# A change to a kernel

A Trainium2 kernel in raw Bass for eight cores. Each change is traced through the code before it is run; then its result is given, and at the end why.

## The inputs

From the reference program:

~~~python
kernel_name = 'mk_seq_postln_d2_jaxref_r8_e6acd0'
~~~

The reference program's inputs, by name, type and shape, before any split over the cores:

~~~text
L0_attn_x: float32 [16, 256, 256]
L0_attn_Wqkv: float32 [768, 256]
L0_attn_Wproj: float32 [256, 256]
L0_ffn_gate_w: float32 [704, 256]
L0_ffn_up_w: float32 [704, 256]
L0_ffn_down_w: float32 [256, 704]
L0_ffn_gate_s: float32 [704]
L0_ffn_up_s: float32 [704]
L0_ffn_down_s: float32 [256]
L1_attn_W_qkv: float32 [8192, 256]
L1_attn_W_z: float32 [4096, 256]
L1_attn_W_a: float32 [32, 256]
L1_attn_W_b: float32 [32, 256]
L1_attn_conv_w: float32 [8192, 1, 4]
L1_attn_A_log: float32 [32]
L1_attn_dt_bias: float32 [32]
L1_attn_norm_w: float32 [128]
L1_attn_W_out: float32 [256, 4096]
L1_ffn_gate_W_packed: int32 [2048, 128]
L1_ffn_gate_scales: float32 [2048, 8]
L1_ffn_up_W_packed: int32 [2048, 128]
L1_ffn_up_scales: float32 [2048, 8]
L1_ffn_down_W_packed: int32 [256, 1024]
L1_ffn_down_scales: float32 [256, 64]
~~~

## The kernel

This version passes the check below. Parts that the changes do not touch are left out, as marked.

~~~python
from contextlib import ExitStack
import concourse.bass as bass
from concourse import mybir
P = 128
F32 = mybir.dt.float32
F32R = mybir.dt.float32r
F16 = mybir.dt.float16
F8 = mybir.dt.float8e4
I32 = mybir.dt.int32
U8 = mybir.dt.uint8
SIGNS = 0x80808080 - (1 << 32)
ALU = mybir.AluOpType
ACT = mybir.ActivationFunctionType
AX = mybir.AxisListType
# ... lines 15 to 70 stand in the diff
    with ExitStack() as ctx:
        def sb(name, shape, dt=F32):
            return ctx.enter_context(nc.sbuf_tensor("sa_" + name, shape, dt))
        bank = ctx.enter_context(nc.psum_tensor("sa_banks", [P, 8, 512], F32))
        w = sb("w_qkv", [P, 2, 768])
        wp = sb("w_proj", [P, 2, 256])
        qz = sb("q_parity", [P, NB, 2, 2, 256])
        kz = sb("k_parity", [P, NB, 2, 2, 256])
        row_of = sb("own_rows", [P, 2])
        minus_of = sb("minus_rows", [P, 2])
        V = sb("v_rows", [P, NB, 2, H, 32])
        S = sb("scores", [P, 4, 384])
        MX = sb("neg_max", [P, NB, 2, 2, 2, P])
        ET = sb("exps", [P, ETS, 2, 512])
        OT = sb("out_sums", [P, 2, 256])
# ... lines 86 to 92 stand in the diff
        s = {k: nc.alloc_semaphore("sa_s_" + k) for k in names}
        ctx.callback(nc.all_engine_barrier)
        ctx.callback(nc.clear_and_free_semaphores, list(s.values()))
        block = ctx.enter_context(nc.Block())
        SUMS, ROWS = 6, 7
        def heads(n):
            b, u = divmod(n, H // 2)
            return b, u // 4, u // 2 % 2, (2 * (u % 2), 2 * (u % 2) + 1)
        def steps(score, turn, weigh, out_turn, out_project, turn_rows, low_rows):
# ... lines 102 to 108 left out
            for j in range(UNITS - LEAD, UNITS + 4):
# ... lines 110 to 114 left out
                elif j == 16:
                    turn_rows(0)
# ... lines 117 to 119 left out
            out_project(1)
            turn_rows(1)
            low_rows(1)
        order = []
        steps(*(lambda i, what=what: order.append((what, i)) for what in "score turn weigh out_turn out_project turn_rows low_rows".split()))
        order = [(what, i) for what, i in order if what != "low_rows" and (what != "weigh" or i < UNITS)]
# ... lines 126 to 131 stand in the diff
                return s["k_kept"], 1
            done = {"score": s["maxed"], "turn": s["biased"], "weigh": s["exps"], "out_turn": s["aoT"], "out_project": s["res"], "turn_rows": norm.s_low}
            return done[order[k][0]], order[k][1] + 1
        @block.sync
        def _(sp):
            sp.dma_start(w[:, :, 0:512], w_qkv[:, :, 0:512]).then_inc(s["qk_loaded"], 16)
            sp.dma_start(XT[:, :, 0:256], xT[:, :, 0:256]).then_inc(s["qk_loaded"], 16)
            for dst, src in constants:
                sp.dma_start(dst, src).then_inc(s["constants"], 16)
            sp.dma_start(w[:, :, 512:768], w_qkv[:, :, 512:768]).then_inc(s["rest_loaded"], 16)
            sp.dma_start(XT[:, :, 256:512], xT[:, :, 256:512]).then_inc(s["rest_loaded"], 16)
            for k in range(unpack.n):
                unpack.sync_load(sp, k)
            sp.dma_start(wp[:, :, :], w_proj).then_inc(s["w_proj"], 16)
            for dst, src in later:
                sp.dma_start(dst, src).then_inc(s_later, 16)
            sp.wait_ge(s_later, 16 * len(later))
        @block.gpsimd
        def _(pool):
            g = nc.gpsimd
            def weigh(j):
                if j < UNITS:
                    pool.wait_ge(s["exps"], j + 1)
                    blocks = ET[:, j % ETS, :, :].rearrange("p i (c r t) -> p (i c) r t", c=2, r=2)[:, :, 0, :]
                    g.affine_select(blocks, blocks, [[0, 4], [1, P]], ALU.is_ge, 0.0, base=0, channel_multiplier=-1).then_inc(s["masked"], 1)
                if j in (1, 3, 5):
# ... lines 158 to 163 stand in the diff
            g.memset(V[:, :, :, :, :], 0.0).then_inc(s["cleared"], 1)
            pool.wait_ge(s["cleared"], 1)
            g.memset(V[:, :, :, :, 16:17], 1.0).then_inc(s["cleared"], 1)
            steps(nothing, nothing, weigh, nothing, out_project, nothing, nothing)
        @block.tensor
        def _(pe):
            t = nc.tensor
            def project(b, k, name, at):
                for ct in range(2):
                    for kk in range(2):
# ... lines 174 to 182 left out
            def score(n):
                b, ct, e, pair = heads(n)
                at = banks("score", n)
                pe.wait_ge(*before("score", n))
# ... lines 187 to 189 left out
                for lo, hi in ((0, P), (P, 256)):
                    for i, j in enumerate(pair):
                        rows = slice(32 * j, 32 * j + 32)
# ... lines 193 to 207 left out
            def turn(k):
# ... lines 209 to 211 left out
                pe.wait_ge(*before("turn", k))
# ... lines 213 to 216 left out
                last.then_inc(s["turned"], 1)
            def cross(n):
                b, ct, e, pair = heads(n)
                at = banks("weigh", n)
                pe.wait_ge(s["biased"], n // 4 + 1)
                pe.wait_ge(*before("weigh", n))
                for k, lo, width in ((0, 0, 256), (1, 256, P)):
                    for i, j in enumerate(pair):
                        rows = slice(32 * j, 32 * j + 32)
# ... lines 226 to 239 left out
            def turn_sums(g):
# ... lines 241 to 247 left out
                last.then_inc(s["rows_turned"], 1)
# ... lines 249 to 255 left out
            def out_turn(b):
                at = banks("out_turn", b)[0]
                pe.wait_ge(s["ao"], 4 * b + 4)
                pe.wait_ge(*before("out_turn", b))
                for ct in range(2):
                    for qt in range(2):
                        o = ct * 256 + qt * P
                        last = t.transpose(bank[:, at, o:o + P], ao[:, qt, ct * P:ct * P + P], c["ident"][:, :])
                last.then_inc(s["ao_turned"], 1)
            def out_project(b):
                at = banks("out_project", b)[0]
                pe.wait_ge(s["aoT"], b + 1)
                pe.wait_ge(*before("out_project", b))
                pe.wait_ge(s["w_proj"], 16)
                for qt in range(2):
                    for ct in range(2):
                        last = t.matmul(bank[:, at, qt * 256:qt * 256 + 256], aoT[:, ct, qt * P:qt * P + P], wp[:, ct, :], start=ct == 0, stop=ct == 1)
# ... lines 273 to 279 stand in the diff
            project(0, 0, "q_done", SUMS)
            project(0, 1, "k_done", ROWS)
            pe.wait_ge(s["constants"], 16 * len(constants))
            steps(score, turn, weigh, out_turn, out_project, turn_rows, low_rows)
        @block.scalar
        def _(act):
            a = nc.scalar
            a.preload_act_table(ACT.Exp)
            def keep_q(b):
                act.wait_ge(s["q_done"], b + 1)
                for e in range(2):
                    a.activation(qz[:, b, :, e, :], bank[:, SUMS, :].rearrange("p (k t) -> p k t", k=2), ACT.Copy, scale=c["parity"][:, e:e + 1]).then_inc(s["q_kept"], 1)
# ... lines 292 to 296 left out
            def keep_v(b, at):
# ... lines 298 to 300 left out
                a.activation(V[:, b, :, :, 0:16], bank[:, at, :].rearrange("p (k h d) -> p k h d", k=2, d=16), ACT.Copy).then_inc(s["v_kept"], 1)
# ... lines 302 to 311 left out
            def weigh(j):
# ... lines 313 to 318 left out
                if j % 2 and 3 <= j <= UNITS + 1:
                    g = (j - 3) // 2
                    act.wait_ge(s["summed"], g + 1)
                    if g >= 2:
                        act.wait_ge(s["rows_turned"], g - 1)
                    a.activation(OT[:, g % 2, :], bank[:, SUMS, 0:256], ACT.Copy).then_inc(s["sums_kept"], 1)
            def out_turn(b):
                act.wait_ge(s["ao_turned"], b + 1)
                if b:
# ... lines 328 to 334 stand in the diff
            keep_q(0)
            steps(score, nothing, weigh, out_turn, nothing, turn_rows, nothing)
        @block.vector
        def _(dve):
            v = nc.vector
            def score(n):
                b, ct, e, pair = heads(n)
                at = banks("score", n)
# ... lines 343 to 351 left out
            def turn(k):
                b, ct = divmod(k, 2)
                dve.wait_ge(s["turned"], k + 1)
                rows = qz[:, b, ct, :, :]
                v.tensor_tensor(rows, bank[:, banks("turn", k)[0], :].rearrange("p (e t) -> p e t", e=2), rows, ALU.add).then_inc(s["biased"], 1)
            def weigh(j):
                if j % 2 and 5 <= j <= UNITS + 3:
                    g = (j - 5) // 2
                    b, ct, e, _ = heads(2 * g)
                    rows = bank[:, ROWS, 0:256].rearrange("p (t j c) -> p t j c", t=2, j=4)
                    dve.wait_ge(s["rows_turned"], g + 1)
                    v.reciprocal(rsum[:, g % 2, :, :], rows[:, :, :, 16]).then_inc(s["rsum"], 1)
# ... lines 364 to 366 left out
                    v.tensor_tensor(ao[:, :, :].rearrange("p t (c j e d) -> p c e t j d", c=2, j=4, e=2)[:, ct, e, :, :, :], rows[:, :, :, 0:16],
                                    rsum[:, g % 2, :, :].unsqueeze(3).to_broadcast([P, 2, 4, 16]), ALU.mult).then_inc(s["ao"], 1)
# ... lines 369 to 371 left out
            def out_project(b):
                if b == 0:
                    dve.wait_ge(s_later, 16 * len(later))
                dve.wait_ge(s["projected"], b + 1)
                rows = X[:, b * 2:b * 2 + 2, :]
                v.tensor_tensor(rows, bank[:, banks("out_project", b)[0], :].rearrange("p (t e) -> p t e", t=2), rows, ALU.add).then_inc(s["res"], 1)
                dve.wait_ge(s["res"], b + 1)
                norm.vector_stats(nc, dve, X, b)
                norm.vector_var(nc, dve, b)
# ... lines 381 to 387 stand in the diff
            v.memset(c["eps6"][:, :], 1e-6)
            v.memset(c["mhalf"][:, :], -0.5)
            dve.wait_ge(s["constants"], 16 * len(constants))
            v.tensor_scalar(row_of[:, :], c["parity"][:, :], -4.0, None, ALU.mult)
            v.tensor_scalar(minus_of[:, :], c["parity"][:, :], 4.0, None, ALU.mult).then_inc(s["parities"], 1)
            v.tensor_copy(c["ident16"][:, :], c["ident"][:, :])
            dve.wait_ge(s["k_done"], 1)
            dve.wait_ge(s["parities"], 1)
            for e in range(2):
                v.tensor_scalar(kz[:, 0, :, e, :], bank[:, ROWS, :].rearrange("p (k t) -> p k t", k=2), row_of[:, e:e + 1], minus_of[:, 1 - e:2 - e],
# ... lines 398 to 404 stand in the diff
    first_col = [sum(sizes[:i]) for i in range(IT)]
    with ExitStack() as ctx:
        def sb(what, shape, dt=F32):
            return ctx.enter_context(nc.sbuf_tensor(f"{name}_{what}", shape, dt))
        bank = ctx.enter_context(nc.psum_tensor(name + "_banks", [P, 8, 512], F32))
        gact = sb("gate_act", [P, 2, 512])
        h = sb("inter", [P, 2, 512])
# ... lines 412 to 426 stand in the diff
        def stored(i):
            o, m = first_col[i], sizes[i]
            if scaled_by is None:
                return wgu[:, :, :, o:o + m].rearrange("p a k n -> p (a k) n"), wd[0:m, i, :]
            return wgu[:, :, :, o:o + m], wd[:, i % 2, i // 2 * 256:i // 2 * 256 + 256]
        def whole(i):
            return stored(i) if scaled_by is None else (guw[:, i % 2, :, :], dnw[:, i % 2, :])
        def rest_of_weights(engine, nc_engine, i):
            m = sizes[i]
            engine.wait_ge(s["w_high"], i + 1)
            if i >= RING:
                engine.wait_ge(s["down"], i - RING + 1)
            gu, dn = whole(i)
            nc_engine.tensor_tensor(wL[:, i % RING, :, 0:m], gu, wH[:, i % RING, :, 0:m], ALU.subtract)
            nc_engine.tensor_tensor(dL[0:m, i % RING, :], dn, dH[0:m, i % RING, :], ALU.subtract).then_inc(s["w_low"], 1)
        @block.gpsimd
        def _(pool):
            g = nc.gpsimd
            for i in range(IT):
# ... lines 446 to 449 left out
                else:
                    if i == 0:
                        pool.wait_ge(s_scales, 16 * 24)
                    if i >= 2:
                        pool.wait_ge(s["w_low"], i - 1)
                    gu, dn = stored(i)
                    o = first_col[i]
                    by = scales[:, 0:2, o:o + P].unsqueeze(2).to_broadcast([P, 2, 2, P])
                    g.tensor_tensor(guw[:, i % 2, :, :].rearrange("p (a k) n -> p a k n", a=2), gu, by, ALU.mult)
                    g.tensor_tensor(dnw[:, i % 2, :], dn, scales[:, 2, i // 2 * 256:i // 2 * 256 + 256], ALU.mult).then_inc(s["w_scaled"], 1)
                    if i == 0:
                        before.gpsimd_rstd(nc, pool, c["mhalf"], 0)
            if ahead is not None:
# ... lines 463 to 469 stand in the diff
                for k in range(2):
                    sp.wait_ge(norm.s_xn, 2 * k + 2)
                    sp.dma_start(out[:, 2 * k:2 * k + 2, :], X[:, 2 * k:2 * k + 2, :]).then_inc(s_stored, 16)
                sp.wait_ge(s_stored, 32)
        @block.tensor
        def _(pe):
            t = nc.tensor
            def down(i):
                m = sizes[i]
                pe.wait_ge(s["h_low"], i + 1)
                for tt in range(4):
                    for k, (a, b) in enumerate(((hH, dH), (hH, dL), (hL, dH))):
                        last = t.matmul(bank[:, 4 + tt, 0:256], a[0:m, i % HRING, tt * P:tt * P + P], b[0:m, i % RING, :],
                                        start=i == 0 and k == 0, stop=i == IT - 1 and k == 2)
                    if i == IT - 1 and tt % 2:
                        last.then_inc(s["down_half"], 1)
                if i < IT - 1:
# ... lines 487 to 493 stand in the diff
                    if i >= 2:
                        pe.wait_ge(s[free], i - 1)
                        if m < P:
                            pe.sem_inc(s["passed"], 1)
                    n = 0
                    for w, x in ((wH, XH), (wH, XL), (wL, XH)) if before is None else ((wH, XH), (wL, XH), (wH, XL)):
                        if w is wL:
                            pe.wait_ge(s["w_low"], i + 1)
                        elif x is XL and before is not None:
                            pe.wait_ge(before.s_low, 1)
                        for kk in range(2):
                            last = t.matmul(bank[0:m, b + i % 2, :], w[:, i % RING, 2 * a + kk, 0:m], x[:, kk, :], start=n == 0, stop=n == 5)
                            n += 1
                    last.then_inc(s[what], 1)
                if i >= LAG:
                    down(i - LAG)
# ... lines 510 to 516 stand in the diff
            def split(i):
                m = sizes[i]
                gu, dn = whole(i)
                if scaled_by is not None:
                    act.wait_ge(s["w_scaled"], i + 1)
                if i >= RING:
                    act.wait_ge(s["down"], i - RING + 1)
                a.activation(wH[:, i % RING, :, 0:m], gu, ACT.Copy)
                a.activation(dH[0:m, i % RING, :], dn, ACT.Copy).then_inc(s["w_high"], 1)
            def high(i):
                m = sizes[i]
                act.wait_ge(s["inter"], i + 1)
                if i >= HRING:
                    act.wait_ge(s["down"], i - HRING + 1)
                a.activation(hH[0:m, i % HRING, :], h[0:m, i % 2, :], ACT.Copy).then_inc(s["h_high"], 1)
# ... lines 532 to 538 stand in the diff
                    act.wait_ge(s["inter"], i - 1)
                scale = whole_scale if gate_scale is None else gate_scale[0:m, i:i + 1]
                a.activation(gact[0:m, i % 2, :], bank[0:m, i % 2, :], func, scale=scale).then_inc(s["gate_kept"], 1)
                if i + 2 < IT:
                    split(i + 2)
                high(i)
                if ahead is not None and i == IT - 2:
                    a.activation(ahead[1], ahead[0], ACT.Copy).then_inc(s["ahead_high"], 1)
# ... lines 547 to 553 stand in the diff
            def low(i):
                m = sizes[i]
                dve.wait_ge(s["h_high"], i + 1)
                if i >= HRING:
                    dve.wait_ge(s["down"], i - HRING + 1)
                v.tensor_tensor(hL[0:m, i % HRING, :], h[0:m, i % 2, :], hH[0:m, i % HRING, :], ALU.subtract).then_inc(s["h_low"], 1)
            if scaled_by is not None:
                before.vector_stats(nc, dve, X, 0)
                before.vector_var(nc, dve, 0)
# ... lines 563 to 566 left out
            for i, m in enumerate(sizes):
                dve.wait_ge(s["gate_kept"], i + 1)
                dve.wait_ge(s["upped"], i + 1)
                if i >= 2:
                    dve.wait_ge(s["h_low"], i - 1)
                dve.sem_inc(s["passed"], 1)
                if up_scale is None:
                    ins = v.scalar_tensor_tensor(h[0:m, i % 2, :], bank[0:m, 2 + i % 2, :], whole_scale, gact[0:m, i % 2, :], ALU.mult, ALU.mult)
                else:
                    ins = v.scalar_tensor_tensor(h[0:m, i % 2, :], bank[0:m, 2 + i % 2, :], up_scale[0:m, i:i + 1], gact[0:m, i % 2, :], ALU.mult, ALU.mult)
                ins.then_inc(s["inter"], 1)
                if scaled_by is not None and i + 2 < IT:
                    rest_of_weights(dve, v, i + 2)
# ... lines 580 to 600 stand in the diff
    def __init__(self, ctx, nc, packed, values):
        self.nc, self.packed, self.n = nc, packed, len(packed)
        self.words = ctx.enter_context(nc.sbuf_tensor("up_words", [P, self.n, 2048], I32))
        self.bytes = ctx.enter_context(nc.sbuf_tensor("up_bytes", [P, self.n, 512], I32))
        self.part = ctx.enter_context(nc.sbuf_tensor("up_parts", [P, 2, 512], I32))
        self.values = values
        names = ["loaded%d" % k for k in range(self.n)] + "joined parts made".split()
        self.s = {k: ctx.enter_context(nc.semaphore("s_up_" + k)) for k in names}
    def sync_load(self, sp, k):
        sp.dma_start(self.words[:, k, :], self.packed[k]).then_inc(self.s[f"loaded{k}"], 16)
# ... lines 611 to 637 left out
class Decays:
    def __init__(self, ctx, nc, c, XT, w_ab, ab_rows, bank, spare, nbeta, NT, scratch):
        self.nc, self.c, self.XT, self.bank, self.nbeta, self.NT = nc, c, XT, bank, nbeta, NT
        self.tmp = spare[:, 0, 0:4 * NT * 32].rearrange("p (k t h) -> p k t h", k=4, t=NT)
        self.cols = spare[:, 1, 0:NT * 32]
        self.turned = ctx.enter_context(nc.sbuf_tensor("decay_rows", [P, P], F32))
        self.w, self.row = w_ab, ab_rows
        self.scratch, self.s_scratch = scratch
        self.s = {k: ctx.enter_context(nc.semaphore("s_ab_" + k)) for k in ("projected", "scalar", "vector", "cast", "turned", "kept")}
        self.ab = bank[:, 0, 0:NT * 64].rearrange("p (t n) -> p t n", n=64)
        self.first = bank[:, 1:3, :].rearrange("p b (j t) -> p (b j) t", j=2)
    def sync_store(self, sp):
        sp.wait_ge(self.s["kept"], 1)
        for tt in range(self.NT):
            sp.dma_start(self.scratch[tt // 2, :, tt % 2, :], self.turned[tt * 32:tt * 32 + 32, :]).then_inc(self.s_scratch, 16)
# ... lines 653 to 668 left out
    def tensor_turn(self, pe):
        self.nc.tensor.transpose(self.bank[:, 3, 0:P], self.cols, self.c["ident"][:, :]).then_inc(self.s["turned"], 1)
    def scalar_row(self, act):
        self.nc.scalar.activation(self.row[:, 2, :], self.row[:, 1, :], ACT.Exp).then_inc(self.s["scalar"], 1)
# ... lines 673 to 683 left out
    def scalar_decays(self, act):
        act.wait_ge(self.s["vector"], 3)
        self.nc.scalar.activation(self.cols.rearrange("p (t h) -> p t h", t=self.NT), self.tmp[:, 1, :, :], ACT.Exp, scale=-1.0).then_inc(self.s["scalar"], 1)
    def scalar_rows(self, act):
        act.wait_ge(self.s["turned"], 1)
        self.nc.scalar.activation(self.turned[:, :], self.bank[:, 3, 0:P], ACT.Copy).then_inc(self.s["kept"], 1)
    def vector_inputs(self, dve):
        dve.wait_ge(self.s["projected"], 1)
        self.nc.vector.tensor_tensor(self.tmp[:, 0, :, :], self.ab[:, :, 0:32], self.row[:, 0, :].unsqueeze(1).to_broadcast([P, self.NT, 32]),
                                     ALU.add).then_inc(self.s["vector"], 1)
    def vector_logs(self, dve):
        v, s, tmp = self.nc.vector, self.s, self.tmp
        dve.wait_ge(s["scalar"], 5)
        v.scalar_tensor_tensor(tmp[:, 0, :, :], tmp[:, 0, :, :], 0.0, tmp[:, 2, :, :], ALU.max, ALU.add).then_inc(s["vector"], 1)
        dve.wait_ge(s["vector"], 2)
        v.tensor_tensor(tmp[:, 1, :, :], tmp[:, 0, :, :], self.row[:, 2, :].unsqueeze(1).to_broadcast([P, self.NT, 32]), ALU.mult).then_inc(s["vector"], 1)
    def vector_beta(self, dve):
        v, s, tmp = self.nc.vector, self.s, self.tmp
        dve.wait_ge(s["scalar"], 4)
        v.tensor_scalar(tmp[:, 3, :, :], tmp[:, 3, :, :], -1.0, -1.0, ALU.mult, ALU.add).then_inc(s["vector"], 1)
        dve.wait_ge(s["vector"], 4)
        v.reciprocal(self.nbeta[:, :, :], tmp[:, 3, :, :]).then_inc(s["vector"], 1)
def linear_attention(nc, c, X, XT, XH, XL, scratch, w_in, w_out, taps, first_loads, MP2, moves, NH, NP):
    N = NH
    NT = 4 * NP
    with ExitStack() as ctx:
        def sb(name, shape, dt=F32):
            return ctx.enter_context(nc.sbuf_tensor(name, shape, dt))
        def sem(name):
            return ctx.enter_context(nc.semaphore(name))
        bank = ctx.enter_context(nc.psum_tensor("delta_banks", [P, 8, 512], F32))
# ... lines 715 to 723 left out
        norm = sb("qk_norm", [P, 8])
# ... lines 725 to 734 left out
        pair = sb("pair_columns", [P, P], F16)
# ... lines 736 to 781 left out
        def packed(x, lv):
# ... lines 783 to 789 left out
        def _(sp):
            for i in range(NH + 3):
# ... lines 792 to 805 left out
                if 0 < i < NH:
                    if i >= 2:
                        sp.wait_ge(s["scanned"], i * 4)
                    sp.dma_start(aspread[:, :, :].rearrange("p (b j) n -> p b (j n)", b=2),
                                 scratch[0][:, 2 * i:2 * i + 2, :, :].rearrange("b j t n -> b (j t n)").unsqueeze(0).to_broadcast([P, 2, 512])).then_inc(s["spread"], 16)
# ... lines 811 to 816 left out
            for dst, src, loaded in moves:
                sp.dma_start(dst, src).then_inc(loaded, 16)
        @block.gpsimd
        def _(pool):
            g = nc.gpsimd
            def seeds(m):
# ... lines 823 to 826 left out
                g.tensor_copy(nbs[:, :, :].rearrange("p t (b j) -> p t b j", b=2),
                              nbeta[:, :, m * 2:m * 2 + 2].rearrange("p (b t) j -> p t b j", t=2)).then_inc(s["cols"], 1)
                pool.wait_ge(s["cols"], m + 1)
# ... lines 830 to 833 left out
            def kqv_low(m):
                pool.wait_ge(s["kqv_high"], m)
                g.tensor_tensor(wL[:, :, :], w[:, :, :], wH[:, :, :], ALU.subtract).then_inc(s["kqv_low"], 1)
            def z_low(m):
                pool.wait_ge(s["z_high"], m + 1)
                g.tensor_tensor(wzL[:, :, :], wz[:, :, :], wzH[:, :, :], ALU.subtract).then_inc(s["z_low"], 1)
            def square(m, which):
# ... lines 841 to 845 left out
                else:
                    pool.wait_ge(decays.s["turned"], 1)
                g.tensor_tensor(sq[:, which, :], cv[:, K + which, :], cv[:, K + which, :], ALU.mult).then_inc(s["sq_done"], 1)
            def rnorm(m, which):
# ... lines 850 to 853 left out
                g.tensor_tensor(rr[:, o:o + 4], norm[:, o:o + 4], c["mhalf"][:, 0:4], ALU.pow).then_inc(s["rnorm"], 1)
            def wo_low(o):
                pool.wait_ge(s["out_high"], o + 1)
                g.tensor_tensor(woL[:, :, :], wo[:, :, :], woH[:, :, :], ALU.subtract).then_inc(s["out_low"], 1)
            def y_low(o):
                pool.wait_ge(s["y_high"], o + 1)
                g.tensor_tensor(yL[:, :, :], yT[:, :, :], yH[:, :, :], ALU.subtract).then_inc(s["y_low"], 1)
            def gain_pow(o):
                pool.wait_ge(s["gain_in"], o + 1)
                g.tensor_tensor(ogp[:, :], og[:, :], c["mhalf"][:, 0:8], ALU.pow).then_inc(s["gain_pow"], 1)
            def scale_rows(o):
                pool.wait_ge(s["gain_done"], o + 1)
                pool.wait_ge(s["y_raw"], o * 2 + 2)
                for t in range(1 if o == N - 1 else 2):
                    rows_t = y[:, t, :].rearrange("p (k d) -> p k d", k=4)
                    g.tensor_tensor(rows_t, rows_t, gain[:, 4 * t:4 * t + 4].unsqueeze(2).to_broadcast([P, 4, P]), ALU.mult).then_inc(s["y_scaled"], 1)
# ... lines 870 to 881 left out
            def front():
                g.memset(pair[:, :], 1.0).then_inc(s["pair"], 1)
                pool.wait_ge(s["pair"], 1)
# ... lines 885 to 895 left out
            def step(n):
                later, ahead, now, solving, output = heads_at(n)
# ... lines 898 to 910 left out
            def drain():
                before, last = N - 2, N - 1
# ... lines 913 to 920 left out
        def _(act):
            a = nc.scalar
            def scale_out(m, ct):
# ... lines 924 to 928 left out
                a.activation(cv[:, ct, :], bank[:, PB[ct], :], ACT.Copy, scale=cw[:, m % 2, ct, 3:4]).then_inc(s["conv_scaled"], 1)
            def kqv_high(m):
                act.wait_ge(s["kqv_loaded"], m * 16)
                act.wait_ge(s["proj"], m * 4)
                a.activation(wH[:, :, :], w[:, :, :], ACT.Copy).then_inc(s["kqv_high"], 1)
            def z_high(m):
# ... lines 935 to 937 left out
                a.activation(wzH[:, :, :], wz[:, :, :], ACT.Copy).then_inc(s["z_high"], 1)
            def wo_high(o):
# ... lines 940 to 942 left out
                a.activation(woH[:, :, :], wo[:, :, :], ACT.Copy).then_inc(s["out_high"], 1)
            def y_high(o):
# ... lines 945 to 947 left out
                a.activation(yH[:, :, :], yT[:, :, :], ACT.Copy).then_inc(s["y_high"], 1)
            def silu(m, ct):
                act.wait_ge(s["conv_done"], m * 4 + ct + 1)
                a.activation(cv[:, ct, :], cv[:, ct, :], ACT.Silu).then_inc(s["silu_done"], 1)
            def norm_of(m, which):
                act.wait_ge(s["ss_done"], m * 2 + which + 1)
                a.activation(norm[:, 4 * which:4 * which + 4], bank[:, PB[which], 0:4], ACT.Identity, bias=c["eps6"][:, 0:1]).then_inc(s["norm_done"], 1)
            def keep_v(m, half):
                act.wait_ge(s["v_turned"], m * 2 + half + 1)
                if m >= 2:
                    act.wait_ge(s["r2_kept" if half else "r1_kept"], m - 1)
# ... lines 959 to 1019 left out
            def step(n):
                later, ahead, now, solving, output = heads_at(n)
# ... lines 1022 to 1058 left out
            def drain():
                before, last = N - 2, N - 1
# ... lines 1061 to 1073 left out
        def _(dve):
# ... lines 1075 to 1084 left out
            def scan(m, k):
# ... lines 1086 to 1091 left out
                by = aspread if m else decays.first
# ... lines 1093 to 1133 left out
            def gated(h, j):
# ... lines 1135 to 1150 left out
            def first_t(n):
# ... lines 1152 to 1154 left out
                v.tensor_tensor(T16[:, :, :].rearrange("p g (k t) -> p (g k) t", k=4), M16[:, :, :].rearrange("p g (k t) -> p (g k) t", k=4),
                                pair[:, :].unsqueeze(1).to_broadcast([P, 8, P]), ALU.mult).then_inc(s["t_first"], 1)
            def residual(h, half):
                dve.wait_ge(s["r2" if half else "r1"], h + 1)
                if half:
                    dve.wait_ge(s["v2_kept"], h + 1)
                v.tensor_tensor(RR[:, :], bank[:, WB, :], VT2[:, h % 2, half, :], ALU.add).then_inc(s["r2_kept" if half else "r1_kept"], 1)
            def solved(h, half):
                dve.wait_ge(s["c2" if half else "c1"], h + 1)
                v.tensor_tensor(W[:, half, :], bank[:, WB, :], W0[:, :], ALU.add).then_inc(s["w2_kept" if half else "w1_kept"], 1)
            def carried(h):
                dve.wait_ge(s["v2"], h + 1)
                rows = VT2[:, h % 2, 1, :]
                v.tensor_tensor(rows, bank[:, WB, :], rows, ALU.add).then_inc(s["v2_kept"], 1)
# ... lines 1169 to 1190 left out
            def step(n):
                later, ahead, now, solving, output = heads_at(n)
# ... lines 1193 to 1231 left out
            def drain():
                before, last = N - 2, N - 1
# ... lines 1234 to 1255 left out
        def _(pe):
# ... lines 1257 to 1280 left out
            def turn_v(m, half):
                pe.wait_ge(s["silu_done"], m * 4 + V1 + 1)
                if m >= 3:
                    pe.wait_ge(s["added"], (m - 3) * 2 + half + 1)
# ... lines 1285 to 1288 left out
            def keys(m, b):
# ... lines 1290 to 1298 left out
                for r, rhs in ((0, kn[:, :]), (1, cv[:, Q, :])):
                    to = keys_bank(m, b, r)
# ... lines 1301 to 1394 left out
            def residual(h, half):
                pe.wait_ge(s["w0b_kept" if half else "w0a_kept"], h + 1)
                pe.wait_ge(s["minus_i"], h + 1)
                products(h, matrix(h, 0, 2 * half), W0, "r2" if half else "r1")
            def correction(h, half):
                pe.wait_ge(s["r2_kept" if half else "r1_kept"], h + 1)
# ... lines 1401 to 1404 left out
            def rows_out(h, half):
                to = rows_bank(h, half)
                if half == 0:
                    pe.wait_ge(s["w2_kept" if to == WB else "w1_kept"], h + 1)
# ... lines 1409 to 1418 left out
            def step(n):
                later, ahead, now, solving, output = heads_at(n)
# ... lines 1421 to 1462 left out
            def drain():
                before, last = N - 2, N - 1
# ... lines 1465 to 1484 left out
def program(nc, a, out, NB=16, NH=16):
    NT = 2 * NB
    with ExitStack() as ctx:
        def sb(name, shape, dt=F32):
            return ctx.enter_context(nc.sbuf_tensor(name, shape, dt))
        X = sb("X", [P, NT, 256])
        XT = sb("XT", [P, 2, NT * P])
        XH, XL = sb("XT_high", [P, 2, NT * P], F32R), sb("XT_low", [P, 2, NT * P], F32R)
# ... lines 1493 to 1496 left out
        s_out = ctx.enter_context(nc.semaphore("s_out"))
        scratch = (nc.dram_tensor("decay_scratch", (NT // 2, 32, 2, P), F32, kind="Internal").ap(), ctx.enter_context(nc.semaphore("s_scratch")))
        s_later = ctx.enter_context(nc.semaphore("s_later"))
# ... lines 1500 to 1502 left out
        w_high, w_low = sb("w_kqv_high", [P, 2, 512], F32R), sb("w_kqv_low", [P, 2, 512], F32R)
        w_ab, ab_rows = sb("w_ab_sb", [P, 2, 64]), sb("ab_rows", [P, 3, 32])
        values = sb("f1_values", [P, 3, 2, 2048], F8)
        with ExitStack() as own:
            def sw(name, shape):
                return own.enter_context(nc.sbuf_tensor(name, shape, F32))
            wgu, wd = sw("f0_wgu", [P, 2, 2, 704]), sw("f0_wd", [P, 6, 256])
            gs, us, ds = sw("f0_gs", [P, 6]), sw("f0_us", [P, 6]), sw("f0_ds", [P, 256])
            later = [(X[:, :, :], a["x"])]
            later += [const(k) for k in ("level", "norm_w")]
            later += [(w_kqv[:, :, :], a["w_in"][0][:, :, 0:512]), (taps[:, 0, :, :], a["taps"][0]), (w_ab[:, :, :], a["w_ab"]),
                      (ab_rows[:, 0:2, :], a["rows"].to_broadcast([P, 2, 32]))]
            later += [(wgu[:, 0, :, :], a["wg0"]), (wgu[:, 1, :, :], a["wu0"]),
# ... lines 1516 to 1523 stand in the diff
            assert (NH - 1) % 3 == 0
            scales = matrices[:, 1:3, :, :, :].rearrange("p a k b t -> p (a k b t)").rearrange("p (m n) -> p m n", m=3)
            s_scales = own.enter_context(nc.semaphore("f1_scales_loaded"))
# ... lines 1527 to 1533 stand in the diff
    def feat(w):
        return w.reshape(-1, 2, 128).transpose(2, 1, 0)
    x = i["L0_attn_x"]
    B = x.shape[0]
    T = B * 256
    xf = x.reshape(T, 256)
    a = {"x": xf.reshape(T // 128, 128, 256).transpose(1, 0, 2), "xT": feat(xf)}
# ... lines 1541 to 1544 left out
    def cols(s):
# ... lines 1546 to 1569 left out
    after = np.where(r[None] > r[:, None], np.float32(1e30), np.float32(0))
# ... lines 1571 to 1587 left out
~~~

## The check

Each version is built for the chip and then run in the instruction-level simulator with its race detector on. The run must end, and the outputs must be finite and agree with the reference within bounds. A version can fail by a data race, a semaphore race, a deadlock, NaN or inf, wrong values, a read of memory that it has not written, or a refusal by the build. The simulator fills memory that was never written with NaN and refuses most reads of bytes that still belong to an earlier tile. The race detector takes semaphore waits and drains, with what follows from them, as order. Queue order serves between TensorE's matmuls and transposes, except in the row-tile case below; on another engine it does not order a compute instruction's write after an earlier compute instruction's read, whatever the distance. It also counts as data races, when nothing orders them, two engines on one PSUM bank and 32-partition quadrant, reads included; two matmuls from different row tiles of one tiling mode into one bank and quadrant; and two Pool instructions in which different Q7 cores both read or both write the same 16 partitions, the cores being counted from each operand's start partition. A wait on an engine's compute instruction covers its earlier compute instructions. Most reads of SBUF or PSUM bytes last written under another tensor's name are refused, padding included.

## Change 1, to the kernel above

~~~diff
--- before.py
+++ after.py
@@ -15,56 +15,61 @@
 LN_EPS = 1e-5
 CORES = 8
 class Norm:
-    def __init__(self, ctx, nc, name, tiles):
+    def __init__(self, ctx, nc, name, tiles, groups=1, strided=False):
         def sb(what, shape):
             return ctx.enter_context(nc.sbuf_tensor(f"{name}_{what}", shape, F32))
-        self.tiles = tiles
-        self.stats = sb("stats", [P, tiles, 6])
-        self.mv = sb("mean_var", [P, tiles, 2])
-        self.var = sb("var_eps", [P, tiles])
-        self.rstd = sb("rstd", [P, tiles])
+        self.tiles, self.groups, self.strided = tiles, groups, strided
+        self.stats = sb("stats", [P, groups, tiles, 6])
+        self.mv = sb("mean_var", [P, groups, tiles, 2])
+        self.var = sb("var_eps", [P, groups, tiles])
+        self.rstd = sb("rstd", [P, groups, tiles])
         names = "var_steps rstd_done xn_done xn_turned high_kept low_kept".split()
         self.s_step, self.s_rstd, self.s_xn, self.s_turned, self.s_high, self.s_low = (ctx.enter_context(nc.semaphore(f"{name}_{n}")) for n in names)
+    def tile(self, u, k):
+        return k * self.groups + u if self.strided else u * self.tiles + k
+    def part(self, columns, u):
+        if self.strided:
+            return columns.rearrange("p a (k g c) -> p (a k) g c", g=self.groups, c=P)[:, :, u, :]
+        n = self.tiles * P
+        return columns[:, :, u * n:u * n + n]
     def vector_stats(self, nc, dve, X, u):
         for k in range(self.tiles):
-            last = nc.vector.bn_stats(self.stats[:, k, :], X[:, u * self.tiles + k, :])
+            last = nc.vector.bn_stats(self.stats[:, u, k, :], X[:, self.tile(u, k), :])
         last.then_inc(self.s_step, 1)
     def vector_var(self, nc, dve, u):
         dve.wait_ge(self.s_step, u * 3 + 1)
         for k in range(self.tiles):
-            last = nc.vector.bn_aggr(self.mv[:, k, :], self.stats[:, k, :])
+            last = nc.vector.bn_aggr(self.mv[:, u, k, :], self.stats[:, u, k, :])
         last.then_inc(self.s_step, 1)
         dve.wait_ge(self.s_step, u * 3 + 2)
-        nc.vector.tensor_scalar(self.var[:, :], self.mv[:, :, 1], LN_EPS, None, ALU.add).then_inc(self.s_step, 1)
+        nc.vector.tensor_scalar(self.var[:, u, :], self.mv[:, u, :, 1], LN_EPS, None, ALU.add).then_inc(self.s_step, 1)
     def gpsimd_rstd(self, nc, pool, mhalf, u):
         pool.wait_ge(self.s_step, u * 3 + 3)
-        nc.gpsimd.tensor_tensor(self.rstd[:, :], self.var[:, :], mhalf[:, 0:self.tiles], ALU.pow).then_inc(self.s_rstd, 1)
+        nc.gpsimd.tensor_tensor(self.rstd[:, u, :], self.var[:, u, :], mhalf[:, 0:self.tiles], ALU.pow).then_inc(self.s_rstd, 1)
     def vector_rows(self, nc, dve, X, u):
         dve.wait_ge(self.s_rstd, u + 1)
         for k in range(self.tiles):
-            row = X[:, u * self.tiles + k, :]
-            nc.vector.tensor_scalar(row, row, self.mv[:, k, 0:1], self.rstd[:, k:k + 1], ALU.subtract, ALU.mult).then_inc(self.s_xn, 1)
-    def tensor(self, nc, pe, X, banks, ident, u, odd_even):
+            row = X[:, self.tile(u, k), :]
+            nc.vector.tensor_scalar(row, row, self.mv[:, u, k, 0:1], self.rstd[:, u, k:k + 1], ALU.subtract, ALU.mult).then_inc(self.s_xn, 1)
+    def tensor(self, nc, pe, X, pair, ident, u, odd_even):
+        to = pair.rearrange("p a (k c) -> p a k c", c=P)
         for k in range(self.tiles):
             pe.wait_ge(self.s_xn, u * self.tiles + k + 1)
             for kk in range(2):
                 cols = slice(kk, 256, 2) if odd_even else slice(kk * P, kk * P + P)
-                last = nc.tensor.transpose(banks[kk][:, k * P:k * P + P], X[:, u * self.tiles + k, cols], ident[:, :])
+                last = nc.tensor.transpose(to[:, kk, k, :], X[:, self.tile(u, k), cols], ident[:, :])
         last.then_inc(self.s_turned, 1)
-    def scalar(self, nc, act, banks, XT, XH, u):
+    def scalar(self, nc, act, pair, XH, u, XT=None):
         act.wait_ge(self.s_turned, u + 1)
-        n = self.tiles * P
-        for kk in range(2):
-            for out in ((XH,) if XT is None else (XT, XH)):
-                last = nc.scalar.activation(out[:, kk, u * n:u * n + n], banks[kk][:, 0:n], ACT.Copy)
-            last.then_inc(self.s_high, 1)
-    def vector_low(self, nc, dve, banks, XH, XL, u):
-        n = self.tiles * P
-        for kk in range(2):
-            dve.wait_ge(self.s_high, u * 2 + kk + 1)
-            last = nc.vector.tensor_tensor(XL[:, kk, u * n:u * n + n], banks[kk][:, 0:n], XH[:, kk, u * n:u * n + n], ALU.subtract)
-        last.then_inc(self.s_low, 1)
-def softmax_attention(nc, c, X, XT, XH, XL, xT, w_qkv, w_proj, NB, constants, later, s_later, packed, values):
+        nc.scalar.activation(self.part(XH, u), self.turned(pair), ACT.Copy).then_inc(self.s_high, 1)
+        if XT is not None:
+            nc.scalar.activation(self.part(XT, u), self.turned(pair), ACT.Copy)
+    def vector_low(self, nc, dve, pair, XH, XL, u):
+        dve.wait_ge(self.s_high, u + 1)
+        nc.vector.tensor_tensor(self.part(XL, u), self.turned(pair), self.part(XH, u), ALU.subtract).then_inc(self.s_low, 1)
+    def turned(self, pair):
+        return pair.rearrange("p a (k c) -> p (a k) c", c=P) if self.strided else pair
+def softmax_attention(nc, c, X, XT, XH, XL, xT, w_qkv, w_proj, NB, constants, later, s_later, packed, values, to_scale):
     H = 16
     UNITS = NB * H // 2
     LEAD, SETS, ETS = 6, 3, 6
@@ -86,7 +91,7 @@
         rsum = sb("rsums", [P, 2, 2, 4])
         ao = sb("out_rows", [P, 2, 256])
         aoT = sb("out_cols", [P, 2, 256])
-        norm = Norm(ctx, nc, "sa_norm", 2)
+        norm = Norm(ctx, nc, "sa_norm", 2, groups=2)
         unpack = Unpack(ctx, nc, packed, values)
         names = ("qk_loaded rest_loaded constants w_proj cleared parities q_done k_done v_done q_kept k_kept v_kept scored maxed turned biased crossed exps masked "
                  "summed sums_kept rows_turned rsum ao ao_turned aoT projected res").split()
@@ -126,6 +131,9 @@
         def banks(what, i):
             k = 2 * (order.index((what, i)) % SETS)
             return k, k + 1
+        def rows_turned(b):
+            k = banks("turn_rows", b)[0]
+            return bank[:, k:k + 2, 0:256]
         def before(what, i):
             k = order.index((what, i)) - SETS
             if k < 0:
@@ -158,6 +166,10 @@
                     unpack.gpsimd_join(pool, j // 2)
             def out_project(b):
                 norm.gpsimd_rstd(nc, pool, c["mhalf"], b)
+                if b == 0:
+                    pool.wait_ge(s_later, 16 * len(later))
+                    for weights, by in to_scale:
+                        g.tensor_tensor(weights, weights, by, ALU.mult)
             def nothing(i):
                 pass
             g.memset(MX[:, :, :, :, :, :], 0.0)
@@ -273,7 +285,7 @@
                 last.then_inc(s["projected"], 1)
             def turn_rows(b):
                 pe.wait_ge(*before("turn_rows", b))
-                norm.tensor(nc, pe, X, [bank[:, k, :] for k in banks("turn_rows", b)], c["ident"], b, False)
+                norm.tensor(nc, pe, X, rows_turned(b), c["ident"], b, False)
             def low_rows(b):
                 pass
             pe.wait_ge(s["qk_loaded"], 32)
@@ -328,7 +340,7 @@
                     act.wait_ge(s["projected"], b)
                 a.activation(aoT[:, :, :], bank[:, banks("out_turn", b)[0], :].rearrange("p (k t) -> p k t", k=2), ACT.Copy).then_inc(s["aoT"], 1)
             def turn_rows(b):
-                norm.scalar(nc, act, [bank[:, k, :] for k in banks("turn_rows", b)], None, XH, b)
+                norm.scalar(nc, act, rows_turned(b), XH, b)
             def nothing(i):
                 pass
             act.wait_ge(s["constants"], 16 * len(constants))
@@ -381,7 +393,7 @@
             def turn_rows(b):
                 norm.vector_rows(nc, dve, X, b)
             def low_rows(b):
-                norm.vector_low(nc, dve, [bank[:, k, :] for k in banks("turn_rows", b)], XH, XL, b)
+                norm.vector_low(nc, dve, rows_turned(b), XH, XL, b)
             def nothing(i):
                 pass
             v.memset(c["one"][:, :], 1.0)
@@ -398,7 +410,7 @@
                                 ALU.mult, ALU.add).then_inc(s["k_kept"], 1)
             dve.wait_ge(s["cleared"], 2)
             steps(score, turn, weigh, nothing, out_project, turn_rows, low_rows)
-def gated_ffn(nc, name, c, X, XT, XH, XL, wgu, wd, scaled_by, sizes, func, gate_scale, up_scale, down_scale, odd_even, out, s_stored, ahead=None):
+def gated_ffn(nc, name, c, X, XT, XH, XL, wgu, wd, scaled_by, sizes, func, gate_scale, up_scale, odd_even, out, s_stored, ahead=None):
     IT = len(sizes)
     LAG, RING, HRING = 2, 4, 3
     whole_scale = 1.0 if scaled_by is None else Unpack.SCALE
@@ -412,15 +424,13 @@
         hH, hL = sb("inter_high", [P, HRING, 512], F32R), sb("inter_low", [P, HRING, 512], F32R)
         wH, wL = sb("gate_up_high", [P, RING, 4, P], F32R), sb("gate_up_low", [P, RING, 4, P], F32R)
         dH, dL = sb("down_high", [P, RING, 256], F32R), sb("down_low", [P, RING, 256], F32R)
-        norm = Norm(ctx, nc, name + "_norm", 4)
-        names = "w_scaled w_high w_low gated upped gate_kept inter h_high h_low down down_half scaled res passed ahead_high".split()
+        norm = Norm(ctx, nc, name + "_norm", 2, groups=2)
+        names = "w_scaled w_high w_low gated upped gate_kept inter h_high h_low down down_half res passed ahead_high".split()
         s = {k: ctx.enter_context(nc.semaphore(f"{name}_s_{k}")) for k in names}
         block = ctx.enter_context(nc.Block())
-        tail_banks = [bank[:, 0, :], bank[:, 1, :]]
+        tail_banks = [bank[:, 0:2, u * 256:u * 256 + 256] for u in range(2)]
         before = Norm(ctx, nc, name + "_before", 4) if scaled_by is not None else None
-        before_banks = [bank[:, 4, :], bank[:, 5, :]]
-        if down_scale is not None:
-            scaled = sb("down_scaled", [P, 4, 256])
+        before_banks = bank[:, 4:6, :]
         if scaled_by is not None:
             scales, s_scales = scaled_by
             guw, dnw = sb("gate_up_weights", [P, 2, 4, P]), sb("down_weights", [P, 2, 256])
@@ -463,7 +473,8 @@
                 whole_w, high_w, low_w = ahead
                 pool.wait_ge(s["ahead_high"], 1)
                 g.tensor_tensor(low_w, whole_w, high_w, ALU.subtract)
-            norm.gpsimd_rstd(nc, pool, c["mhalf"], 0)
+            for u in range(2):
+                norm.gpsimd_rstd(nc, pool, c["mhalf"], u)
         @block.sync
         def _(sp):
             if out is not None:
@@ -487,7 +498,7 @@
                     last.then_inc(s["down"], 1)
             if before is not None:
                 before.tensor(nc, pe, X, before_banks, c["ident"], 0, odd_even)
-                pe.wait_ge(before.s_high, 2)
+                pe.wait_ge(before.s_high, 1)
             for i, m in enumerate(sizes):
                 pe.wait_ge(s["w_high"], i + 1)
                 for a, b, what, free in ((0, 0, "gated", "gate_kept"), (1, 2, "upped", "inter")):
@@ -510,7 +521,8 @@
             for i in range(IT - LAG, IT):
                 down(i)
             if out is None:
-                norm.tensor(nc, pe, X, tail_banks, c["ident"], 0, odd_even)
+                for u in range(2):
+                    norm.tensor(nc, pe, X, tail_banks[u], c["ident"], u, odd_even)
         @block.scalar
         def _(act):
             a = nc.scalar
@@ -532,7 +544,7 @@
             for i in range(2):
                 split(i)
             if before is not None:
-                before.scalar(nc, act, before_banks, None, XH, 0)
+                before.scalar(nc, act, before_banks, XH, 0)
             for i, m in enumerate(sizes):
                 act.wait_ge(s["gated"], i + 1)
                 if i >= 2:
@@ -547,7 +559,8 @@
             if ahead is not None:
                 a.preload_act_table_set("natural_log_exp_and_others")
             if out is None:
-                norm.scalar(nc, act, tail_banks, XT, XH, 0)
+                for u in range(2):
+                    norm.scalar(nc, act, tail_banks[u], XH, u, XT)
         @block.vector
         def _(dve):
             v = nc.vector
@@ -580,21 +593,16 @@
                 low(i)
             for half in range(2):
                 dve.wait_ge(s["down_half"], half + 1)
-                tiles = slice(2 * half, 2 * half + 2)
-                src, rows = bank[:, 4 + 2 * half:6 + 2 * half, 0:256], X[:, tiles, :]
-                if down_scale is not None:
-                    v.tensor_tensor(scaled[:, tiles, :], src, down_scale[:, :].unsqueeze(1).to_broadcast([P, 2, 256]), ALU.mult).then_inc(s["scaled"], 1)
-                    dve.wait_ge(s["scaled"], half + 1)
-                    src = scaled[:, tiles, :]
-                    v.tensor_tensor(rows, src, rows, ALU.add).then_inc(s["res"], 1)
-                else:
-                    v.scalar_tensor_tensor(rows, src, whole_scale, rows, ALU.mult, ALU.add).then_inc(s["res"], 1)
-            dve.wait_ge(s["res"], 2)
-            norm.vector_stats(nc, dve, X, 0)
-            norm.vector_var(nc, dve, 0)
-            norm.vector_rows(nc, dve, X, 0)
+                src, rows = bank[:, 4 + 2 * half:6 + 2 * half, 0:256], X[:, 2 * half:2 * half + 2, :]
+                v.scalar_tensor_tensor(rows, src, whole_scale, rows, ALU.mult, ALU.add).then_inc(s["res"], 1)
+                dve.wait_ge(s["res"], half + 1)
+                norm.vector_stats(nc, dve, X, half)
+                norm.vector_var(nc, dve, half)
+            for half in range(2):
+                norm.vector_rows(nc, dve, X, half)
             if out is None:
-                norm.vector_low(nc, dve, tail_banks, XH, XL, 0)
+                for half in range(2):
+                    norm.vector_low(nc, dve, tail_banks[half], XH, XL, half)
 class Unpack:
     SCALE = 64.0
     OPS = 5
@@ -1516,8 +1524,9 @@
                       (wd[:, 0:5, :], a["wd0"][0:640, :].rearrange("(i p) n -> p i n", p=P)), (wd[0:64, 5, :], a["wd0"][640:704, :]),
                       (gs[:, :], a["gs0"]), (us[:, :], a["us0"]), (ds[:, :], a["ds0"].to_broadcast([P, 256]))]
             softmax_attention(nc, c, X, XT, XH, XL, a["xT"], a["w_qkv0"], a["w_proj0"], NB, [const(k) for k in ("ident", "causal", "parity")], later, s_later,
-                              (a["pg"], a["pu"], a["pd"]), values)
-            gated_ffn(nc, "f0", c, X, XT, XH, XL, wgu, wd, None, [P] * 5 + [64], ACT.Silu, gs, us, ds, False, None, None,
+                              (a["pg"], a["pu"], a["pd"]), values,
+                              [(wd[:, 0:5, :], ds[:, :].unsqueeze(1).to_broadcast([P, 5, 256])), (wd[0:64, 5, :], ds[0:64, :])])
+            gated_ffn(nc, "f0", c, X, XT, XH, XL, wgu, wd, None, [P] * 5 + [64], ACT.Silu, gs, us, False, None, None,
                       ahead=(w_kqv[:, :, :], w_high[:, :, :], w_low[:, :, :]))
         with ExitStack() as own:
             matrices = own.enter_context(nc.sbuf_tensor("delta_matrices", [P, 3, 4, 2, 384], F32))
@@ -1527,7 +1536,7 @@
             moves = [(scales[16 * g:16 * g + 16, k, :], a[n][g:g + 1, :].to_broadcast([16, 2048]), s_scales) for k, n in enumerate(("sg", "su", "sd")) for g in range(8)]
             linear_attention(nc, c, X, XT, XH, XL, scratch, a["w_in"], a["w_out"], a["taps"], (w_kqv, w_high, w_low, taps, w_ab, ab_rows), matrices, moves,
                              NH, NB // 2)
-            gated_ffn(nc, "f1", c, X, XT, XH, XL, values[:, 0:2, :, :], values[:, 2, :, :], (scales, s_scales), [P] * 16, ACT.Gelu_apprx_tanh, None, None, None,
+            gated_ffn(nc, "f1", c, X, XT, XH, XL, values[:, 0:2, :, :], values[:, 2, :, :], (scales, s_scales), [P] * 16, ACT.Gelu_apprx_tanh, None, None,
                       True, out, s_out)
 def _layout(i):
     import numpy as np
~~~

### Trace

1. Hunks in order.
 - `Norm`: gains `groups` and `strided`; `stats`, `mean_var`, `var_eps` and `rstd` get a group axis; `tensor`, `scalar` and `vector_low` take one `pair` view. `s_high` now rises once per group (was twice), and the XT copy comes after that increment.
 - Softmax: `groups=2`; `rows_turned(b)` is `bank[:, k:k+2, 0:256]`; Pool scales `wd` by `ds` in `out_project(0)`.
 - FFN: the tail norm becomes 2 tiles × 2 groups; `tail_banks[u] = bank[:, 0:2, u*256:u*256+256]`; `before_banks = bank[:, 4:6, :]`; PE waits `before.s_high` for 1.
 - FFN DVE tail: statistics per half, no `down_scale`, no semaphore `scaled`; two `vector_rows`, then two `vector_low`.
 - Call sites: new argument `to_scale`; `down_scale` dropped.

2. Shapes. In softmax, `part(XH, u)` is columns 256u to 256u+255 of both kk, so [P, 2, 256], equal to `bank[:, k:k+2, 0:256]`. `to[:, kk, k, :]` puts tile k of half kk in bank kk, columns 128k. The old code placed it the same way. For `before`, 4 tiles give [P, 2, 512] over banks 4 and 5, and each transpose still writes 128 columns of one bank. Shapes and layout agree.

3. Softmax semaphores. `scalar` increments `s_high` to u+1 after both banks are read, and `vector_low` waits for u+1. XT is None there, so ACT makes no later read of the pair. `s_low` reaches u+1, which is what `before(...)` expects from `turn_rows`. PE overwrites those banks only behind it. That stage is ordered.

4. Statistics counts. u=0: stats makes `s_step` 1, aggr 2, add 3; Pool waits 3. u=1: stats makes 4, the wait is `u*3+1` = 4, then 5 and 6; Pool waits 6. `s_rstd` reaches 1 and 2, and `vector_rows` waits for 1 and 2. `s_xn` climbs to 4; the storing loop waits 2 and 4, and PE waits 1, 2, 3, 4. The rows written in place at u=0 follow the `bn_stats` reads through the `s_step` waits and `s_rstd`. No deadlock appears in these counts.

5. Does the `wd` scaling read loaded bytes? `pool.wait_ge(s_later, 16 * len(later))` covers `wd`, `ds` and the rest, since `later` lists both. Sync issues those DMAs after `unpack.sync_load`, which has no wait in its printed body, so the wait can be met. Operands are fp32 in SBUF, legal for GpSimd. `wd[0:64, 5, :]` and `wd[:, 0:5, :]` both start at partition 0, so core and partition stay matched, and their bytes are disjoint. The f0 reads of `wd` come after the softmax `all_engine_barrier`. Column 5 is scaled only in rows 0 to 63, and f0 uses `wd[0:m, i, :]` with m=64 there. Since (h·wd)·ds equals h·(wd·ds), the value is kept to rounding.

6. DVE residual in f0. `scalar_tensor_tensor(rows, src, 1.0, rows, mult, add)` takes one PSUM and one SBUF tensor, as f1 already did. `s["res"]` is waited for half+1 before `bn_stats` reads the rows. Half 0 reads banks 4 and 5, which PE finished at `down_half` 1 (incremented at tt=1), while PE writes banks 6 and 7 for tt=2 and 3. Different banks, so nothing clashes.

7. `before` in f1. ACT reads banks 4 and 5 into XH with XT None, increments `s_high` to 1, and PE waits for 1. The printed PE loop waits `before.s_low` 1 before the XL matmuls. The DVE call to `before.vector_low` lies in left-out lines, so its argument is not judged. In what is printed, the counts match.

8. Tail of f0, where `out is None`. PE runs `tensor(u=0)` into banks 0 and 1, columns 0:256, and increments `s_turned` to 1. ACT waits 1 and reads banks 0 and 1, columns 0:256. PE goes on to u=1: `pe.wait_ge(self.s_xn, 3)`, then transposes into banks 0 and 1, columns 256:512. Does anything put ACT's group 0 reads before that write? `s_xn` 3 comes from DVE's `vector_rows(1)`, which needs `s_rstd` 2, from Pool, which needs `s_step` 6, from DVE. None of these waits on ACT's `s_high`. DVE issues both `vector_rows` before any `vector_low`, so DVE has not waited on `s_high` by then either. ACT's read of bank 0 and PE's write to bank 0 cover the same four quadrants and nothing orders them. Disjoint columns do not help: the Trainium skill's page on PSUM says a different address in the same bank and quadrant still collides.

9. Same tail, second pair. `scalar` does `part(XH, u)` and increments `s_high`, then runs `activation(self.part(XT, u), self.turned(pair), ACT.Copy)`, which reads the pair again with no increment. DVE waits `s_high` u+1 and reads the same `pair` in `vector_low`. At u=0 the XT copy of banks 0 and 1 and the DVE subtraction from banks 0 and 1 both follow the one increment, unordered. The old code increased `s_high` only after XT and XH were both read from bank kk, so DVE met no ACT read in that bank. The same page lists ScalarE-read against VectorE-read on one bank and quadrant as a collision. At u=1 it repeats.

10. Could the u=0 XT read be ordered by something later? DVE's `vector_low(0)` waits only for `s_high` 1. The wait for 2 comes in `vector_low(1)`, too late for the first pair, and after it the u=1 XT read is still open. DVE's read of group 0 also stands unordered against PE's group 1 transposes: DVE's `s_high` 1 follows only `s_turned` 1.

11. Weighing. Semaphore counts, shapes, operands and weight scaling hold, and softmax runs clean in the printed lines. The first fault met is in f0's tail: PE's group 1 transposes against ACT's group 0 reads in banks 0 and 1, followed by ACT's XT copy against DVE's subtraction. Both lack an ordering wait on every schedule, so the detector should report a PSUM bank conflict, ahead of any check of values.

Verdict before the run: it fails with a data race (chance of passing: 4 in 100).

### Result

The version failed with a data race.

~~~text
PsumBankConflict: PSUM bank conflict (core 0): Activation READ(f0_banks) and the earlier PE WRITE(f0_banks) both use PSUM bank 0, partitions 0-31, and nothing orders them: the earlier instruction is PE instruction #421 and engine Activation is only synchronized with PE instructions through #420.
Prior Instruction I-1077 :  PE Matmult wait:S[f0_norm_xn_done]>=3 out=[dt.float32@f0_banks_set+256:[[4096, 128], [1, 128]]] in=[dt.float32@c_ident_set:[[128, 128], [1, 128]], dt.float32@X_set+512:[[1024, 128], [1, 128]]] start_tensor_calc=True stop_tensor_calc=True is_transpose=True tile_size=(128, 128) tile_position=(0, 0) 
Current Instruction I-1132 : ACT Activation wait:S[f0_norm_xn_turned]>=1 out=[dt.float32r@XT_high_set:[[1024, 128], [512, 2], [1, 256]]] in=[dt.float32@f0_banks_set:[[4096, 128], [512, 2], [1, 256]], 0, 1, 0] func=ActivationFunctionType.Copy  update:S[f0_norm_high_kept]++1
~~~

## Trying a fix

Step 8 found this: I-1077 is PE's transpose behind `f0_norm_xn_done` 3 into `f0_banks` at +256, and I-1132 is ACT's group 0 read into `XT_high`. Each group needs its own pair of banks. Step 9's unordered XT copy needs `s_high` raised after it.

~~~diff
--- before.py
+++ after.py
@@ -62,7 +62,7 @@
     def scalar(self, nc, act, pair, XH, u, XT=None):
         act.wait_ge(self.s_turned, u + 1)
-        nc.scalar.activation(self.part(XH, u), self.turned(pair), ACT.Copy).then_inc(self.s_high, 1)
         if XT is not None:
             nc.scalar.activation(self.part(XT, u), self.turned(pair), ACT.Copy)
+        nc.scalar.activation(self.part(XH, u), self.turned(pair), ACT.Copy).then_inc(self.s_high, 1)
     def vector_low(self, nc, dve, pair, XH, XL, u):
         dve.wait_ge(self.s_high, u + 1)
@@ -429,5 +429,5 @@
         s = {k: ctx.enter_context(nc.semaphore(f"{name}_s_{k}")) for k in names}
         block = ctx.enter_context(nc.Block())
-        tail_banks = [bank[:, 0:2, u * 256:u * 256 + 256] for u in range(2)]
+        tail_banks = [bank[:, 2 * u:2 * u + 2, 0:256] for u in range(2)]
         before = Norm(ctx, nc, name + "_before", 4) if scaled_by is not None else None
         before_banks = bank[:, 4:6, :]
~~~

Group 1 moves to banks 2 and 3. DVE's last reads there precede its `vector_rows(1)`, so PE's wait for `s_xn` 3 covers them; ACT and DVE use group 0 in banks 0 and 1 meanwhile. With XH copied last, `s_high` covers both ACT reads before DVE subtracts. Counts and space stay the same. The remaining risk is a second fault in the `wd` scaling or behind left-out lines, which looks small. Chance of passing: 88 in 100.

The patched version passed the check.

The run confirms, in the simulator and not on a chip, that both hunks together clear the check; neither was tested alone. The patch cures the fault and keeps the two groups. It gives up DVE's subtraction running beside ACT's XT copy. "Each group needs its own pair of banks" is too strong: a PE wait for the f0 norm's `s_low` 1 before group 1's transposes would also serve, with XH still copied last, at the cost of overlap between the groups.

## Why change 1 failed

The deciding rule, in the message and in the Trainium skill's page on PSUM, goes by bank and quadrant, so disjoint columns do not separate two engines. Before the change, one group of four tiles raised `s_turned` only after its last transpose, so PE wrote nothing more there while ACT read.

A chip could be harmed where the accesses overlap: that page gives `PSUM_COLLISION` with status 1004 and wrong data for colliding readers. This was not run on a chip.

The trace in hindsight. The forecast of a data race was right, and step 8 decided it.

Step 9's second fault was never reported by a run. The patched version removes it by making the XT copy first, but no run tested that hunk alone. Step 10's DVE read against PE's group 1 transposes is gone too, through the separate banks.

Step 7 left `before.vector_low` open because its lines are left out. The patch does not touch those lines, so its pass settles that doubt for the check.

To carry over. When one transpose-and-copy stage is split into groups, check for each group's first PE write that its waits lead back to the other engines' earlier reads and writes of the same PSUM bank and quadrant, whatever the columns. Check also that the increment another engine waits for sits on the last access that the wait must cover, or on a later compute instruction of the same engine.
